# A change to a kernel

A Trainium2 kernel in raw Bass. Each change is traced through the code before it is run; then its result is given, and at the end why.

## The inputs

From the reference program:

~~~python
kernel_name = 'mk_xattn_ffn_d2_seqx_r4_1cfae7'
~~~

The reference program's inputs, by name, type and shape:

~~~text
x: float32 [4, 512, 512]
ctx_1024: float32 [4, 512, 256]
L0_xattn_Wq: float32 [128, 256]
L0_xattn_bq: float32 [128]
L0_xattn_Wk: float32 [128, 256]
L0_xattn_bk: float32 [128]
L0_ffn_w_router: float32 [512]
L0_ffn_wq: float32 [512, 2048]
L0_ffn_bq: float32 [2048]
L0_ffn_wk: float32 [512, 1024]
L0_ffn_bk: float32 [1024]
L0_ffn_wv: float32 [512, 1024]
L0_ffn_bv: float32 [1024]
L0_ffn_wo: float32 [2048, 512]
L0_ffn_w_gate: float32 [512, 2048]
L0_ffn_w_up: float32 [512, 2048]
L0_ffn_w_down: float32 [2048, 512]
L0_ffn_ln1_w: float32 [512]
L0_ffn_ln2_w: float32 [512]
L1_xattn_Wq: float32 [512, 512]
L1_xattn_bq: float32 [512]
L1_xattn_Wk: float32 [256, 512]
L1_xattn_bk: float32 [512]
L1_xattn_Wv: float32 [256, 512]
L1_xattn_bv: float32 [512]
L1_xattn_Wkv_dca: float32 [256, 1024]
L1_xattn_bkv_dca: float32 [1024]
L1_xattn_qn_w: float32 [32]
L1_xattn_qn_b: float32 [32]
L1_xattn_kn_w: float32 [32]
L1_xattn_kn_b: float32 [32]
L1_xattn_kn_dca_w: float32 [32]
L1_xattn_kn_dca_b: float32 [32]
L1_xattn_Wo: float32 [512, 512]
L1_xattn_bo: float32 [512]
L1_ffn_gate_w: float32 [512, 32]
L1_ffn_w_gate: float32 [32, 512, 352]
L1_ffn_w_up: float32 [32, 512, 352]
L1_ffn_w_down: float32 [32, 352, 512]
L1_ffn_sw_gate: float32 [512, 704]
L1_ffn_sw_up: float32 [512, 704]
L1_ffn_sw_down: float32 [704, 512]
~~~

## The kernel

This version passes the check below. Parts that the changes do not touch are left out, as marked.

~~~python
import math
from contextlib import ExitStack
import numpy as np
import concourse.bass as bass
from concourse import mybir
F32 = mybir.dt.float32
F32R = mybir.dt.float32r
I32 = mybir.dt.int32
U32 = mybir.dt.uint32
ALU = mybir.AluOpType
ACT = mybir.ActivationFunctionType
AX = mybir.AxisListType
P = 128
B, S, D = 4, 512, 512
TOK = B * S
NT = TOK // P
# ... lines 17 to 25 left out
    return stack.enter_context(nc.sbuf_tensor(name, shape, dt, side="right"))
def sems(nc, c, prefix, names):
    made = [nc.alloc_semaphore(prefix + n) for n in names.split()]
    c.of_stage += made
    return made
# ... lines 31 to 46 left out
def load_constants(nc, c):
    with ExitStack() as stack:
        ctx_rows = sbuf(nc, stack, "ctx_rows", [P, 2, JT, CTX])
        const_loaded, ctx_even, ctx_odd, turned, copied = sems(
# ... lines 51 to 80 left out
def map_attention(nc, c):
    with ExitStack() as stack:
# ... lines 83 to 121 left out
        def _(dve):
# ... lines 123 to 148 left out
            def add(b, j):
                dve.wait_ge(mixed, b * JT + j + 1)
                row = c.X[:, b * JT + j, :]
# ... lines 152 to 273 left out
        last = nc.vector.bn_aggr(mv[:, t, :], c.stats[:, t, :])
# ... lines 275 to 277 left out
def token_choice_ffn(nc, c):
# ... lines 279 to 287 left out
    with ExitStack() as kept:
# ... lines 289 to 312 left out
        with ExitStack() as stack:
            hs = sbuf(nc, stack, "b_hs", [P, NT, D])
# ... lines 315 to 332 left out
            slots_found, slots_turned, hot_ready, gathered, hot_turned, chain_dve, gate_ready, gate_exp = sems(
# ... lines 334 to 438 left out
        def rms_turned(stack, pre, row, sq, which):
            ms = sbuf(nc, stack, pre + "ms", [P, GROUPS])
            squared, ms_ready, r_ready, row_ready, turned, hT_ready, chained = sems(
# ... lines 442 to 645 left out
        with ExitStack() as stack:
# ... lines 647 to 654 left out
            chain_dve, diff_ready, spread, landed = sems(nc, c, "b_", "chain3 diff_ready spread landed")
# ... lines 656 to 669 left out
            def _(dve):
# ... lines 671 to 674 left out
                def multiply(n):
                    dve.wait_ge(silu_ready, n + 1)
                    dve.wait_ge(upped, n + 1)
                    for g in range(GROUPS):
                        last = nc.vector.tensor_tensor(mid[:, g, :], act_g[:, g, :], c.bank[2 + g][:], ALU.mult)
                    last.then_inc(mid_ready, 1)
                def low_midT(n):
                    dve.wait_ge(midT_ready, n + 1)
                    for g in range(GROUPS):
                        last = nc.vector.tensor_tensor(midT_low[:, g, :], c.bank[4 + g][:], midT_high[:, g, :].bitcast(F32), ALU.subtract)
                    last.then_inc(midT_low_ready, 1)
# ... lines 686 to 756 left out
            def _(pe):
# ... lines 758 to 780 left out
                def down(n, p):
                    pe.wait_ge(midT_ready, n + 1)
                    pe.wait_ge(piece_low, p + 1)
                    for g in range(GROUPS):
                        for k in range(4):
                            for m, w in enumerate((high, low)):
                                nc.tensor.matmul(c.bank[6 + g][:], midT_high[:, g, k * P:(k + 1) * P], w[p % RING][:, k, :],
                                                 start=(n == 0 and k == 0 and m == 0), stop=False)
                    pe.wait_ge(midT_low_ready, n + 1)
                    for g in range(GROUPS):
                        for k in range(4):
                            last = nc.tensor.matmul(c.bank[6 + g][:], midT_low[:, g, k * P:(k + 1) * P], high[p % RING][:, k, :],
                                                    start=False, stop=(n == PARTS - 1 and k == 3))
                    return last
# ... lines 795 to 814 left out
X_HD = D // X_H
X_LAST = 16
class Scores:
# ... lines 818 to 822 left out
        self.row = [gu_flat[:, n * 2 * S:(n + 1) * 2 * S].rearrange("p (a j d) -> p a j d", a=2, j=JT) for n in range(2)]
# ... lines 824 to 834 left out
        self.rows_loaded, self.turned, self.high_ready, self.exact_ready, self.low_ready = [made[2 * n:2 * n + 2] for n in range(5)]
        self.shifted, self.scored, self.max_ready, self.sel_ready = made[10:]
        self.of_stage = made
        self.first, self.at = c.bank[6], 4
# ... lines 839 to 843 left out
        whole = tile.rearrange("p j (h d) -> p (j h) d", d=X_HD)
# ... lines 845 to 859 left out
    def split(self, act, g, kind):
        act.wait_ge(self.turned[kind], g + 1)
        if g >= 3:
            act.wait_ge(self.shifted, (g - 2) * JT)
        self.nc.scalar.copy(self.high[kind][:, g % 3, :], self.first).then_inc(self.high_ready[kind], 1)
        if g >= 1:
            act.wait_ge(self.low_ready[kind], g)
        self.nc.scalar.copy(self.exact[kind][:], self.first).then_inc(self.exact_ready[kind], 1)
# ... lines 868 to 890 left out
    def find_max(self, dve, g, n):
# ... lines 892 to 894 left out
        to = self.nmax[g % 2][:, j, h * X_HD:(h + 2) * X_HD].rearrange("p (h e) -> p h e", e=X_HD)
        self.nc.vector.reduce_max(to[:, :, 1], banks[:, :, S - X_LAST:S], AX.X, negate=True)
        self.nc.vector.reduce_max(to[:, :, 0], banks[:, :, 0:S - X_LAST], AX.X, negate=True).then_inc(self.max_ready, 1)
def project_heads(nc, c):
# ... lines 899 to 901 left out
    with ExitStack() as stack:
# ... lines 903 to 922 left out
        q_loaded, loaded, kv_loaded, affine_loaded, var_ready, rstd_ready, rows_ready, rows_turned, rowsT_ready, ctx_ready = sems(
            nc, c, "x_", "q_loaded loaded kv_loaded affine_loaded var_ready rstd_ready rows_ready rows_turned rowsT_ready ctx_ready")
        q_weights_ready, kv_weights_ready, q_done, kv_done, q_copied, k_copied, hvar_ready, hrstd_ready, squared, dve_chain = sems(
            nc, c, "x_", "q_weights_ready kv_weights_ready q_done kv_done q_copied k_copied hvar_ready hrstd_ready squared dve_chain")
        q_scaled, k_scaled, zeroed, stored_even, stored_odd, sel_loaded = sems(
# ... lines 928 to 936 left out
        def _(sp):
# ... lines 938 to 961 left out
            for b in range(B):
                for tile, name, ready in ((v[:, b % 2], "d_xv", k_copied), (q[b % 2][:], "d_xq", q_scaled), (k[b % 2][:], "d_xk", k_scaled)):
                    if b == B - 1 and ready is not k_copied:
                        continue
                    sp.wait_ge(ready, (b + 1) * (JT if ready is k_copied else 1))
# ... lines 967 to 971 left out
            for g in range(2):
                for turned in early.turned:
                    sp.wait_ge(turned, g + 1)
# ... lines 975 to 1143 left out
E_ = 32
TOPK = 6
EG = 4
EPG = E_ // EG
M = 352
SLOT_TILES = TOK * TOPK // P + E_
# ... lines 1150 to 1159 stand in the diff
    c.hs = sbuf(nc, stack, "f_hs", [P, NT, ROW])
    c.mv = sbuf(nc, stack, "f_mv", [P, NT, 2])
    c.rstd = sbuf(nc, stack, "f_rstd", [P, NT])
    c.index = sbuf(nc, stack, "f_index", [P, NT, 8], U32)
    c.w_gate = sbuf(nc, stack, "f_w_gate", [P, CC, E_])
    c.iota = sbuf(nc, stack, "f_iota", [P, E_])
# ... lines 1166 to 1181 left out
    c.hot_flat = c.arena[:, at:at + TOPK * NT * E_]
# ... lines 1183 to 1196 left out
        of = slice(lo, hi)
# ... lines 1198 to 1209 left out
        this, other = self.best.unsqueeze(3).broadcast_to(among), self.best.unsqueeze(2).broadcast_to(among)
# ... lines 1211 to 1247 left out
def context_attention(nc, c):
# ... lines 1249 to 1256 left out
    with ExitStack() as stack:
# ... lines 1258 to 1276 left out
        const_loaded, w_loaded, zeros_set, zeros_stored, nmax_set, blank_set, v_even, v_odd = sems(
            nc, c, "y_", "const_loaded w_loaded zeros_set zeros_stored nmax_set blank_set v_even v_odd")
        nmax_turned, nmaxT_ready, exp_ready, added_two, added_three = sems(
            nc, c, "y_", "nmax_turned nmaxT_ready exp_ready added_two added_three")
        summed, sums_ready, inverted, scales_ready, main_valued, last_valued, main_scaled, last_scaled = sems(
            nc, c, "y_", "summed sums_ready inverted scales_ready main_valued last_valued main_scaled last_scaled")
        mixed, out_ready, added = sems(nc, c, "y_", "mixed out_ready added")
        stats_ready, var_ready, rstd_ready, rows_ready, rows_turned, rowsT_ready, gated, logitsT_ready, logits_turned, exped = sems(
            nc, c, "y_", "stats_ready var_ready rstd_ready rows_ready rows_turned rowsT_ready gated logitsT_ready logits_turned exped")
        choice_loaded, set_loaded, choice_chain, weighed = sems(nc, c, "y_", "choice_loaded set_loaded choice_chain weighed")
        k_squared, k_var_ready, k_rstd_ready, q_scaled, k_scaled, q_stored, k_stored = sems(
# ... lines 1288 to 1293 left out
        turned, exact_ready, low_ready = early.turned, early.exact_ready, early.low_ready
# ... lines 1295 to 1299 left out
        def _(sp):
# ... lines 1301 to 1317 left out
            for g in range(GROUPS):
                if g == GPB - 1:
                    for ready, name, tile, landed in ((q_scaled, "d_xq", mixedT[1], q_stored), (k_scaled, "d_xk", w_o, k_stored)):
                        sp.wait_ge(ready, 1)
                        sp.dma_start(c.dram[name][B - 1].rearrange("(j p) d -> p j d", p=P), tile[:]).then_inc(landed, 16)
# ... lines 1323 to 1325 left out
                if 2 <= g and g + 2 < GROUPS:
                    for kind in range(2):
                        sp.wait_ge(turned[kind], g + 1)
                    early.load_rows(sp, g + 2)
                for n in range(blanks * g // 12, blanks * (g + 1) // 12) if g < 12 else ():
                    sp.dma_start(blank[n], zeros[:].unsqueeze(1).broadcast_to((P, JT, ROW))).then_inc(zeros_stored, 16)
# ... lines 1332 to 1334 left out
                if 4 <= g < 12:
                    sp.dma_start(blank_y[LEAST + g - 4], zeros[:, 0:D].unsqueeze(1).broadcast_to((P, JT, D))).then_inc(zeros_stored, 16)
            for kind in range(2):
                sp.wait_ge(turned[kind], GROUPS)
                sp.wait_ge(low_ready[kind], GROUPS)
            sp.dma_start(c.gu_in[:, :, 0:M], c.dram["L1_ffn_sw_gate"][:, 0:M].rearrange("(k p) n -> p k n", p=P)).then_inc(set_loaded, 16)
            sp.dma_start(c.gu_in[:, :, M:2 * M], c.dram["L1_ffn_sw_up"][:, 0:M].rearrange("(k p) n -> p k n", p=P)).then_inc(set_loaded, 16)
            sp.wait_ge(inverted, GROUPS)
            sp.dma_start(c.d_in[:, 0:2, :], c.dram["L1_ffn_sw_down"][0:2 * P, :].rearrange("(k p) n -> p k n", p=P)).then_inc(set_loaded, 16)
            sp.dma_start(c.d_in[0:M - 2 * P, 2, :], c.dram["L1_ffn_sw_down"][2 * P:M, :]).then_inc(set_loaded, 16)
# ... lines 1345 to 1392 left out
        def _(dve):
# ... lines 1394 to 1413 left out
            def add_out(t):
                dve.wait_ge(out_ready, t + 1)
                nc.vector.tensor_tensor(c.X[:, t, :], c.X[:, t, :], OUT[t], ALU.add).then_inc(added, 1)
# ... lines 1417 to 1419 left out
            first = Choice(nc, chain, c, 0, NT - JT)
# ... lines 1421 to 1495 left out
            first.weigh().then_inc(weighed, 1)
# ... lines 1497 to 1551 left out
        def _(pe):
# ... lines 1553 to 1645 left out
            for g in range(GROUPS):
                ahead, behind = g + 1 < GROUPS, g >= 1
# ... lines 1648 to 1717 left out
def routed_ffn(nc, c):
# ... lines 1719 to 1723 left out
    with ExitStack() as stack:
        hs, gu_in, d_in, iota, part, steps_of = c.hs, c.gu_in, c.d_in, c.iota, c.part, c.steps_of
        hot, member, members_before = c.hot, c.member, c.members_before
        slots = sbuf(nc, stack, "f_slots", [P, TOPK, NT], U32)
        tile_set = sbuf(nc, stack, "f_tile_set", [1, P], I32)
        tiles_through = sbuf(nc, stack, "f_tiles_through", [1, E_ + TOPK], I32)
# ... lines 1730 to 1737 stand in the diff
        rowT_low = [sbuf(nc, stack, f"e_rowT_low{n}", [P, CC, P], F32R) for n in range(2)]
        silu = [sbuf(nc, stack, f"e_silu{n}", [P, M]) for n in range(2)]
        mid = [sbuf(nc, stack, f"e_mid{n}", [P, M]) for n in range(2)]
# ... lines 1741 to 1743 left out
        tri, expert_diag, tile_expert = spare[:, 0:P], spare[:, P:2 * P], spare[:, 2 * P:3 * P]
        slotsf = spare[:, 3 * P:3 * P + TOPK * NT].rearrange("p (k t) -> p k t", k=TOPK)
        place, work = [c.rowsT[:, n, :].rearrange("p (t e) -> p t e", t=NT) for n in range(2)]
# ... lines 1747 to 1749 left out
        over = c.pair2.rearrange("p t a b -> p (t a b)")
        tiles = sbuf(nc, stack, "r_tiles", [P, E_])
        through = sbuf(nc, stack, "r_through", [P, E_])
        first_slot = sbuf(nc, stack, "r_first_slot", [P, E_])
        expert_of = sbuf(nc, stack, "r_expert_of", [P, 1])
        small = sbuf(nc, stack, "r_small", [P, E_])
        members_ready, counted, expert_ready, expert_turned, dve_chain, slots_ready, table_ready, ones_set, tri_loaded = sems(
            nc, c, "r_", "members_ready counted expert_ready expert_turned dve_chain slots_ready table_ready ones_set tri_loaded")
        weights_ready, counts_taken, choice_ready = sems(nc, c, "r_", "weights_ready counts_taken choice_ready")
        scattered = sems(nc, c, "e_", " ".join(f"scattered{n}" for n in range(SCATTERS)))
        gathered = sems(nc, c, "e_", " ".join(f"gathered{n}" for n in range(GATHERS)))
# ... lines 1761 to 1766 stand in the diff
        row_turned, blocks_turned, rowT_high_ready, rowT_low_ready, gate_done, up_done, silu_ready, mid_ready, mid_turned = sems(
# ... lines 1768 to 1773 stand in the diff
        block = stack.enter_context(nc.Block())
        G, U, XT, HT, Y = [c.bank[0], c.bank[1]], [c.bank[2], c.bank[3]], c.bank[4], c.bank[5], [c.bank[6], c.bank[7]]
        ASKED = [U[n][:, M:M + TOPK] for n in range(2)]
# ... lines 1777 to 1784 stand in the diff
                              sorted_blocks[:, tile, :, r * P:(r + 1) * P]).then_inc(row_loaded[place], 16)
            eng.dma_start(side[place].unsqueeze(1), sorted_tiles[:, tile, D:ROW]).then_inc(row_loaded[place], 16)
        LANDED = 16 * (P // BLOCK + 1)
        @block.sync
        def _(sp):
            def load(n, order, gate, up, down):
                sp.wait_ge(gate_split, n)
                sp.dma_start(gu_in[:, :, 0:M], gate.rearrange(order, p=P)).then_inc(gate_loaded, 16)
                sp.wait_ge(up_split, n)
                sp.dma_start(gu_in[:, :, M:2 * M], up.rearrange(order, p=P)).then_inc(up_loaded, 16)
                sp.wait_ge(down_split, n)
                sp.dma_start(d_in[:, 0:2, :], down[0:2 * P, :].rearrange("(k p) n -> p k n", p=P)).then_inc(down_loaded, 16)
                sp.dma_start(d_in[0:LAST_M, 2, :], down[2 * P:M, :]).then_inc(down_loaded, 16)
            def shared(n):
                half = slice(n * M, (n + 1) * M)
                load(n, "(k p) n -> p k n", c.dram["L1_ffn_sw_gate"][:, half], c.dram["L1_ffn_sw_up"][:, half], c.dram["L1_ffn_sw_down"][half, :])
            def expert(e):
                load(e + 2, "(p k) n -> p k n", *(c.dram[w][bass.ds(e, 1)].rearrange("a k n -> (a k) n")
                              for w in ("L1_ffn_w_gate", "L1_ffn_w_up", "L1_ffn_w_down")))
            sp.dma_start(tri[:], c.dram["i_tri"]).then_inc(tri_loaded, 16)
# ... lines 1805 to 1819 stand in the diff
        def _(pool):
            def arrived(sem, n):
                pool.wait_ge(sem, n)
                pool.nop().then_inc(arrivals_seen, 1)
# ... lines 1824 to 1830 left out
            def split(n, par, place, done=None):
                if done is not None:
                    pool.wait_ge(up_done, done)
                arrived(gate_loaded, 16 * n)
                nc.gpsimd.tensor_copy(gu_high[:, par, :, 0:M], gu_in[:, :, 0:M]).then_inc(high_ready, 1)
                arrived(up_loaded, 16 * n)
                nc.gpsimd.tensor_copy(gu_high[:, par, :, M:2 * M], gu_in[:, :, M:2 * M]).then_inc(high_ready, 1)
                pool.wait_ge(high_ready, 3 * place + 1)
                nc.gpsimd.tensor_tensor(gu_low[:, par, :, 0:M], gu_in[:, :, 0:M], gu_high[:, par, :, 0:M].bitcast(F32),
                                        ALU.subtract).then_inc(gate_split, 1)
                pool.wait_ge(high_ready, 3 * place + 2)
                nc.gpsimd.tensor_tensor(gu_low[:, par, :, M:2 * M], gu_in[:, :, M:2 * M],
                                        gu_high[:, par, :, M:2 * M].bitcast(F32), ALU.subtract).then_inc(up_split, 1)
                if done is not None:
                    pool.wait_ge(down_done, done)
                arrived(down_loaded, 32 * n)
                split_down(par, 3 * place + 3)
# ... lines 1848 to 1850 left out
            for k in range(TOPK):
                pool.wait_ge(slots_ready, k + 1)
                for t in range(NT):
                    n = NT * k + t
                    if n >= SCATTERS:
                        pool.wait_ge(scattered[n % SCATTERS], 16 * (n // SCATTERS))
# ... lines 1857 to 1870 stand in the diff
                                                 bass.IndirectOffsetOnAxis(ap=slots[:, k, t:t + 1], axis=0),
                                                 compute_op=ALU.add).then_inc(gathered[n % GATHERS], 16)
# ... lines 1873 to 1886 stand in the diff
                    (down_loaded, down_split, 32, [(d_in[:, 0:2, :], d_high[:, par, 0:2, :], d_low[:, par, 0:2, :]),
                                                   (d_in[0:LAST_M, 2, :], d_high[0:LAST_M, par, 2, :], d_low[0:LAST_M, par, 2, :])]))
# ... lines 1889 to 1897 stand in the diff
            def silus(i, par):
# ... lines 1899 to 1908 stand in the diff
            def copy_midT(i):
                act.wait_ge(mid_turned, i + 1)
                nc.scalar.copy(midT_high[:, 0:2, :], HT[:, 0:2 * P].rearrange("p (k n) -> p k n", k=2))
# ... lines 1912 to 1918 stand in the diff
                    copy_midT(i - 1)
                if more:
                    copy_rowT(i + 1, 1 - par)
            def routed_steps(i, place, fills, loads=True, stores=True, more=True):
                par = place % 2
                if more:
                    copy_blocks(i + 1, 1 - par)
                    copy_asked(1 - par, (place + 1) % ROWS, fills)
                silus(i, par)
                copy_midT(i - 1)
                if loads:
                    load(i, place)
                if stores:
                    store(i - 2, par)
            def high_part(n, p):
                arrived, _, amount, parts = pieces(n % 2)[p]
                if n > 0:
                    act.wait_ge(arrived, amount * n)
# ... lines 1937 to 1943 left out
            for i in range(NT + 2):
                steps(i, i % 2, old=(i > 0))
                if SECOND_SPLIT <= i < SECOND_SPLIT + 3:
                    high_part(1, i - SECOND_SPLIT)
            act.wait_ge(up_done, NT)
# ... lines 1949 to 1969 stand in the diff
            link = chain.link
            def low_rowT(i, par):
                dve.wait_ge(rowT_high_ready, i + 1)
                nc.vector.tensor_tensor(rowT_low[par][:], XT.rearrange("p (k n) -> p k n", k=CC),
                                        rowT_high[par][:].bitcast(F32), ALU.subtract).then_inc(rowT_low_ready, 1)
            def turn_blocks(i, place, loads):
                dve.wait_ge(rowT_low_ready, i)
                dve.wait_ge(row_loaded[place], LANDED * loads)
                nc.vector.transpose(XT.rearrange("p (n k b) -> p n k b", k=CC, b=BLOCK),
                                    row[place].rearrange("p (n b k) -> p n k b", k=CC, b=BLOCK)).then_inc(blocks_turned, 1)
            def low_blocks(i, par):
                dve.wait_ge(rowT_high_ready, i + 1)
                nc.vector.tensor_tensor(rowT_low[par][:].rearrange("p k (n b) -> p k n b", b=BLOCK),
                                        XT.rearrange("p (n k b) -> p k n b", k=CC, b=BLOCK),
# ... lines 1984 to 1991 stand in the diff
                dve.wait_ge(midT_high_ready, i + 1)
                nc.vector.tensor_tensor(midT_low[:, 0:2, :], HT[:, 0:2 * P].rearrange("p (k n) -> p k n", k=2),
                                        midT_high[:, 0:2, :].bitcast(F32), ALU.subtract)
                nc.vector.tensor_tensor(midT_low[0:LAST_M, 2, :], HT[0:LAST_M, 2 * P:3 * P],
                                        midT_high[0:LAST_M, 2, :].bitcast(F32), ALU.subtract).then_inc(midT_low_ready, 1)
            def multiply(i, par, taken=None):
                dve.wait_ge(silu_ready, i + 1)
                dve.wait_ge(up_done, i + 1)
                if taken is None:
                    nc.vector.tensor_tensor(mid[par][:], silu[par][:], U[par][:, 0:M], ALU.mult).then_inc(mid_ready, 1)
                else:
                    dve.wait_ge(weight_taken, taken)
                    nc.vector.scalar_tensor_tensor(mid[par][:], silu[par][:], row_weight[par][:], U[par][:, 0:M],
                                                   ALU.mult, ALU.mult).then_inc(mid_ready, 1)
            def copy_y(i, par, stored=None):
                dve.wait_ge(down_done, i + 1)
                if stored is not None:
                    dve.wait_ge(y_stored[par], stored)
                nc.vector.tensor_copy(y[par][:], Y[par]).then_inc(y_copied, 1)
            def add_y(i, par):
                dve.wait_ge(down_done, i + 1)
                if i >= NT:
# ... lines 2014 to 2019 stand in the diff
                for whole, high, low in parts:
                    last = nc.vector.tensor_tensor(low, whole, high.bitcast(F32), ALU.subtract)
                last.then_inc(split, 1)
# ... lines 2023 to 2029 stand in the diff
                    add_y(i - 1, (i - 1) % 2)
            def routed_steps(i, place, fills, more=True):
                par = place % 2
                if more:
                    turn_blocks(i + 1, (place + 1) % ROWS, fills)
# ... lines 2035 to 2041 stand in the diff
                link(nc.vector.memset(members_before[:, 0, :], 0.0))
# ... lines 2043 to 2045 left out
            def lay_out_tiles():
                dve.wait_ge(counted, 1)
                nc.vector.tensor_copy(place[:].rearrange("p t e -> p (t e)"), PLACES)
# ... lines 2049 to 2063 left out
                nc.vector.tensor_scalar(expert_diag[:], c.ident[:], expert_of[:], None, ALU.mult).then_inc(expert_ready, 1)
# ... lines 2065 to 2067 left out
            def place_rows():
                link(nc.vector.tensor_tensor(place[:], place[:], first_slot[:].unsqueeze(1).broadcast_to(wide), ALU.add))
                link(nc.vector.tensor_tensor(place[:], place[:], member, ALU.mult))
            def find_slots(k):
                link(nc.vector.scalar_tensor_tensor(work[:], rank, float(k + 1), place[:], ALU.is_equal, ALU.mult))
# ... lines 2073 to 2080 stand in the diff
            link(nc.vector.memset(not_first, 1.0))
            link(nc.vector.memset(not_first[:, :, 0:1], 0.0))
            low_part(0, 0)
            low_rowT(0, 0)
# ... lines 2085 to 2114 left out
                if SECOND_SPLIT <= i < SECOND_SPLIT + 3:
                    low_part(1, i - SECOND_SPLIT)
# ... lines 2117 to 2144 stand in the diff
                pe.wait_ge(members_ready, 1)
                flat, before = member.rearrange("p t e -> p (t e)"), members_before.rearrange("p t e -> p (t e)")
                pe.wait_ge(y_copied, COUNTED - 1)
                nc.tensor.matmul(PLACES, tri[:], flat, start=True, stop=False)
                nc.tensor.matmul(PLACES, ones[:], before, start=False, stop=True)
                pe.wait_ge(y_copied, COUNTED)
                nc.tensor.matmul(TOTALS, ones[:], small[:], start=True, stop=True).then_inc(counted, 1)
            def turn_experts():
                pe.wait_ge(expert_ready, 1)
                pe.wait_ge(y_copied, PLACED - 1)
# ... lines 2155 to 2161 stand in the diff
                for k in range(ME):
                    n = cuts[k + 1] - cuts[k]
                    last = nc.tensor.transpose(HT[0:n, k * P:(k + 1) * P], mid[par][:, cuts[k]:cuts[k + 1]], c.ident[:])
# ... lines 2165 to 2177 left out
            def down(i, par, e, before=None):
                buffer = e % 2
                pe.wait_ge(midT_high_ready, i + 1)
                pe.wait_ge(down_split, e + 1)
                if before is not None:
                    pe.wait_ge(y_copied, before)
                for k in range(ME):
                    n = cuts[k + 1] - cuts[k]
                    for m, w in enumerate((d_high, d_low)):
                        nc.tensor.matmul(Y[par].unsqueeze(1), midT_high[0:n, k, :], w[0:n, bass.ds(buffer, 1), k, :],
                                         start=(k == 0 and m == 0), stop=False)
                pe.wait_ge(midT_low_ready, i + 1)
                for k in range(ME):
                    n = cuts[k + 1] - cuts[k]
                    last = nc.tensor.matmul(Y[par].unsqueeze(1), midT_low[0:n, k, :], d_high[0:n, bass.ds(buffer, 1), k, :],
# ... lines 2193 to 2200 stand in the diff
                    pe.wait_ge(mid_ready, used)
                buffer = e % 2
# ... lines 2203 to 2210 stand in the diff
                    pe.wait_ge(also, 1)
                following = set_of(ahead) if ahead is not None else None
                if old is not None:
# ... lines 2214 to 2220 stand in the diff
            for i in range(1, COUNTED + 1):
                shared_tile(i)
            pe.wait_ge(tri_loaded, 16)
            pe.wait_ge(ones_set, 1)
            count_members()
# ... lines 2226 to 2245 stand in the diff
    c.out = out
    c.of_stage = []
    with ExitStack() as stack:
        c.X = sbuf(nc, stack, "X", [P, NT, D])
        c.ident = sbuf(nc, stack, "ident", [P, P])
# ... lines 2251 to 2254 left out
        half_set, = sems(nc, c, "g_", "half_set")
# ... lines 2256 to 2277 left out
def shape_tables():
# ... lines 2279 to 2284 left out
    first, second = p[:, None] % X_HD == 0, p[:, None] % X_HD == 1
    half = np.arange(X_HD)[None, :] >= X_HD // 2
# ... lines 2287 to 2318 left out
~~~

## The check

Each version is built for the chip and then run in the instruction-level simulator with its race detector on. The run must end, and the outputs must be finite and agree with the reference within bounds. A version can fail by a data race, a semaphore race, a deadlock, NaN or inf, wrong values, a read of memory that it has not written, or a refusal by the build. The simulator fills memory that was never written with NaN and refuses most reads of bytes that still belong to an earlier tile.

## Change 1, to the kernel above

~~~diff
--- before.py
+++ after.py
@@ -1150,10 +1150,14 @@
 ROUTED_TILES = SLOT_TILES - 1
 SHARED_TILES = 2 * NT
 TILES = SHARED_TILES + ROUTED_TILES
+LATE = 8
+R0 = SHARED_TILES - LATE
+R1 = R0 + ROUTED_TILES
+LATE_SET = E_ + 2
 ROW = D + 2 * TOPK
 BLOCK = 32
 ROWS = 4
-SCATTERS = 2
+SCATTERS = 4
 GATHERS = 4
 BETWEEN = 3
 def hold_routing(nc, c, stack):
@@ -1730,8 +1734,8 @@
         ones = sbuf(nc, stack, "e_ones", [P, P])
         gu_high, gu_low = [sbuf(nc, stack, f"e_gu_{part}", [P, 2, CC, 2 * M], F32R) for part in ("high", "low")]
         d_high, d_low = [sbuf(nc, stack, f"e_d_{part}", [P, 2, ME, D], F32R) for part in ("high", "low")]
-        row = [hs[:, n, 0:D] for n in range(ROWS)]
-        side = [hs[:, n, D:ROW] for n in range(ROWS)]
+        row = [c.hot_flat[:, (n + 1) * D:(n + 2) * D] for n in range(ROWS)]
+        side = [c.hot_flat[:, (ROWS + 1) * D + n * 2 * TOPK:(ROWS + 1) * D + (n + 1) * 2 * TOPK] for n in range(ROWS)]
         picked = [sbuf(nc, stack, f"e_picked{n}", [P, TOPK]) for n in range(2)]
         row_weight = [sbuf(nc, stack, f"e_row_weight{n}", [P, 1]) for n in range(2)]
         rowT_high = [sbuf(nc, stack, f"e_rowT_high{n}", [P, CC, P], F32R) for n in range(2)]
@@ -1761,6 +1765,7 @@
         row_loaded = sems(nc, c, "e_", " ".join(f"row_loaded{n}" for n in range(ROWS)))
         y_even, y_odd, asked_copied, weight_taken, x_stored, set_high = sems(
             nc, c, "e_", "y_even y_odd asked_copied weight_taken x_stored set_high")
+        late_added, = sems(nc, c, "e_", "late_added")
         y_stored = [y_even, y_odd]
         gate_loaded, up_loaded, down_loaded, arrivals_seen, high_ready, gate_split, up_split, down_split = sems(
             nc, c, "e_", "gate_loaded up_loaded down_loaded arrivals_seen high_ready gate_split up_split down_split")
@@ -1768,6 +1773,12 @@
             nc, c, "e_", "row_turned blocks_turned rowT_high_ready rowT_low_ready gate_done up_done silu_ready mid_ready mid_turned")
         midT_high_ready, midT_low_ready, down_done, y_copied = sems(
             nc, c, "e_", "midT_high_ready midT_low_ready down_done y_copied")
+        def token_of(i):
+            return NT - LATE + i - R1 if i >= R1 else i % NT
+        def turned(i):
+            return R0 + i - R1 + 1 if i >= R1 else i + 1
+        def gathered_last(m):
+            return NT * (TOPK - 1) + m
         sorted_tiles = c.dram["d_sorted"].rearrange("(t p) d -> p t d", p=P)
         sorted_blocks = c.dram["d_sorted"].rearrange("(t n b) d -> b t n d", n=P // BLOCK, b=BLOCK)
         y_tiles = c.dram["d_y"].rearrange("(t p) d -> p t d", p=P)
@@ -1777,8 +1788,8 @@
         COUNTED, PLACED = 2, 4
         PLACES, TOTALS, EXPERTS = Y[COUNTED % 2], Y[1 - COUNTED % 2][:, 0:E_], Y[PLACED % 2][:, 0:P]
         PE_LOOP = 8
-        LOOP_END = (TILES - 1) // PE_LOOP
-        QUAD_END = (TILES - 1 - ROWS) // ROWS
+        LOOP_END = (R1 - 1) // PE_LOOP
+        QUAD_END = (R1 - 1 - ROWS) // ROWS
         def load_row(eng, tile, place):
             for r in range(P // BLOCK):
                 eng.dma_start(row[place][r * BLOCK:(r + 1) * BLOCK, :].rearrange("b (n q) -> b n q", n=P // BLOCK).unsqueeze(1),
@@ -1805,15 +1816,24 @@
             shared(1)
             for e in range(2):
                 expert(e)
-            for landed in scattered:
-                sp.wait_ge(landed, NT * TOPK // SCATTERS * 16)
-            sp.wait_ge(row_turned, NT + ROWS)
-            for n in range(ROWS):
-                load_row(sp, slice(n, n + 1), n)
+            sp.wait_ge(slots_ready, TOPK)
+            for j in range(TOPK):
+                for landed in scattered:
+                    sp.wait_ge(landed, NT * (j + 1) // SCATTERS * 16)
+                if j >= ROWS:
+                    sp.wait_ge(weight_taken, j - ROWS + 1)
+                    sp.wait_ge(blocks_turned, j - ROWS + 1)
+                load_row(sp, slice(j, j + 1), j % ROWS)
             with sp.Fori(2, E_) as e:
                 expert(e)
-            for t in range(NT):
-                sp.wait_ge(gathered[t % GATHERS], 16 * ((NT * (TOPK - 1) + t) // GATHERS + 1))
+            half = slice(M, 2 * M)
+            load(LATE_SET, "(k p) n -> p k n", c.dram["L1_ffn_sw_gate"][:, half], c.dram["L1_ffn_sw_up"][:, half], c.dram["L1_ffn_sw_down"][half, :])
+            for m in range(NT):
+                t = (m - LATE) % NT
+                if m < LATE:
+                    sp.wait_ge(late_added, m + 1)
+                else:
+                    sp.wait_ge(gathered[m % GATHERS], 16 * (gathered_last(m) // GATHERS + 1))
                 sp.dma_start(c.out.rearrange("b (j p) d -> p (b j) d", p=P)[:, t, :], c.X[:, t, :]).then_inc(x_stored, 16)
             sp.wait_ge(x_stored, 16 * NT)
         @block.gpsimd
@@ -1857,14 +1877,15 @@
                     nc.gpsimd.indirect_dma_start(c.dram["d_sorted"], bass.IndirectOffsetOnAxis(ap=slots[:, k, t:t + 1], axis=0),
                                                  hs[:, t, :], None).then_inc(scattered[n % SCATTERS], 16)
             pool.wait_ge(table_ready, 1)
-            split(3, 1, 0, SHARED_TILES)
+            split(3, 1, 0, R0)
             def expert_done(e):
-                return pool.value_load(tiles_through[0:1, e:e + 1], min_val=1, max_val=TILES)
+                return pool.value_load(tiles_through[0:1, e:e + 1], min_val=1, max_val=R1)
             def gather(numbers):
                 for n in numbers:
-                    k, t = divmod(n, NT)
-                    if t == 0:
-                        arrived(y_copied, pool.value_load(tiles_through[0:1, E_ + k:E_ + k + 1], min_val=SHARED_TILES, max_val=TILES + 2))
+                    k, m = divmod(n, NT)
+                    t = (m - LATE) % NT
+                    if m == 0:
+                        arrived(y_copied, pool.value_load(tiles_through[0:1, E_ + k:E_ + k + 1], min_val=R0, max_val=R1 + 2))
                     if n >= GATHERS:
                         pool.wait_ge(gathered[n % GATHERS], 16 * (n // GATHERS))
                     nc.gpsimd.indirect_dma_start(c.X[:, t, :], None, c.dram["d_y"],
@@ -1873,14 +1894,14 @@
                 return n
             with pool.Fori(2, E_ // 2 - 1) as n:
                 for par in range(2):
-                    done = pool.value_load(tiles_through[0:1, bass.ds(n * 2 + (par - 4), 1)], min_val=1, max_val=TILES)
+                    done = pool.value_load(tiles_through[0:1, bass.ds(n * 2 + (par - 4), 1)], min_val=1, max_val=R1)
                     split(n * 2 + par, par, n * 2 + (par - 3), done)
             for e in range(E_ - 4, E_):
                 split(e + 2, e % 2, e - 1, expert_done(e - 2))
-                if e < E_ - 1:
-                    last = gather(range(BETWEEN * (e - E_ + 4), BETWEEN * (e - E_ + 5)))
-                    pool.wait_ge(gathered[last % GATHERS], 16 * (last // GATHERS + 1))
-            gather(range(BETWEEN * 3, NT * TOPK))
+                last = gather(range(BETWEEN * (e - E_ + 4), BETWEEN * (e - E_ + 5)))
+                pool.wait_ge(gathered[last % GATHERS], 16 * (last // GATHERS + 1))
+            split(LATE_SET, LATE_SET % 2, LATE_SET - 3, expert_done(E_ - 2))
+            gather(range(BETWEEN * 4, NT * TOPK))
         def pieces(par):
             return ((gate_loaded, gate_split, 16, [(gu_in[:, :, 0:M], gu_high[:, par, :, 0:M], gu_low[:, par, :, 0:M])]),
                     (up_loaded, up_split, 16, [(gu_in[:, :, M:2 * M], gu_high[:, par, :, M:2 * M], gu_low[:, par, :, M:2 * M])]),
@@ -1889,9 +1910,9 @@
         @block.scalar
         def _(act):
             def load(i, place):
-                act.wait_ge(weight_taken, i - SHARED_TILES + 1)
-                act.wait_ge(blocks_turned, i - SHARED_TILES + 1)
-                load_row(act, bass.ds(i + ROWS - SHARED_TILES, 1), place)
+                act.wait_ge(weight_taken, i - R0 + 1)
+                act.wait_ge(blocks_turned, i - R0 + 1)
+                load_row(act, bass.ds(i + ROWS - R0, 1), place)
             def copy_asked(par, place, loads):
                 act.wait_ge(row_loaded[place], LANDED * loads)
                 nc.scalar.copy(ASKED[par], side[place][:, TOPK:2 * TOPK]).then_inc(asked_copied, 1)
@@ -1899,10 +1920,10 @@
                 act.wait_ge(gate_done, i + 1)
                 nc.scalar.activation(silu[par][:], G[par][:, 0:M], ACT.Silu).then_inc(silu_ready, 1)
             def copy_rowT(i, par):
-                act.wait_ge(row_turned, i + 1)
+                act.wait_ge(row_turned, turned(i))
                 nc.scalar.copy(rowT_high[par][:], XT.rearrange("p (k n) -> p k n", k=CC)).then_inc(rowT_high_ready, 1)
             def copy_blocks(i, par):
-                act.wait_ge(blocks_turned, i - SHARED_TILES + 1)
+                act.wait_ge(blocks_turned, i - R0 + 1)
                 act.wait_ge(up_done, i - 1)
                 nc.scalar.copy(rowT_high[par][:].rearrange("p k (n b) -> p k n b", b=BLOCK),
                                XT.rearrange("p (n k b) -> p k n b", k=CC, b=BLOCK)).then_inc(rowT_high_ready, 1)
@@ -1912,7 +1933,7 @@
                 nc.scalar.copy(midT_high[0:LAST_M, 2, :], HT[0:LAST_M, 2 * P:3 * P]).then_inc(midT_high_ready, 1)
             def store(i, par):
                 act.wait_ge(y_copied, i + 1)
-                act.dma_start(y_tiles[:, bass.ds(i - SHARED_TILES, 1), :], y[par][:].unsqueeze(1)).then_inc(y_stored[par], 16)
+                act.dma_start(y_tiles[:, bass.ds(i - R0, 1), :], y[par][:].unsqueeze(1)).then_inc(y_stored[par], 16)
             def steps(i, par, old=True, more=True):
                 silus(i, par)
                 if old:
@@ -1949,21 +1970,24 @@
             act.wait_ge(down_done, NT)
             for p in range(3):
                 high_part(2, p)
-            for i in range(NT + 2, SHARED_TILES - 1):
+            for i in range(NT + 2, R0 - 1):
                 steps(i, i % 2)
-            steps(SHARED_TILES - 1, 1, more=False)
-            copy_blocks(SHARED_TILES, 0)
+            steps(R0 - 1, 1, more=False)
+            copy_blocks(R0, 0)
             copy_asked(0, 0, 1)
-            for i in range(SHARED_TILES, SHARED_TILES + ROWS):
-                routed_steps(i, i % ROWS, (i + 1 - SHARED_TILES) // ROWS + 1, stores=(i >= SHARED_TILES + 2))
-            with act.Fori(SHARED_TILES // ROWS + 1, QUAD_END) as n:
+            for i in range(R0, R0 + ROWS):
+                routed_steps(i, i % ROWS, (i + 1 - R0) // ROWS + 1, loads=(i + ROWS - R0 >= TOPK), stores=(i >= R0 + 2))
+            with act.Fori(R0 // ROWS + 1, QUAD_END) as n:
                 for q in range(ROWS):
-                    routed_steps(n * ROWS + q, q, n + ((q + 1) // ROWS + 1 - SHARED_TILES // ROWS))
-            for i in range(QUAD_END * ROWS, TILES):
-                routed_steps(i, i % ROWS, (i + 1 - SHARED_TILES) // ROWS + 1, loads=(i + ROWS < TILES), more=(i + 1 < TILES))
+                    routed_steps(n * ROWS + q, q, n + ((q + 1) // ROWS + 1 - R0 // ROWS))
+            for i in range(QUAD_END * ROWS, R1):
+                routed_steps(i, i % ROWS, (i + 1 - R0) // ROWS + 1, loads=(i + ROWS < R1), more=(i + 1 < R1))
+            copy_rowT(R1, R1 % 2)
+            for i in range(R1, TILES):
+                steps(i, i % 2, more=(i + 1 < TILES))
+                if i < R1 + 2:
+                    store(i - 2, i % 2)
             copy_midT(TILES - 1)
-            for i in range(TILES - 2, TILES):
-                store(i, i % 2)
         @block.vector
         def _(dve):
             chain = Chain(dve, dve_chain)
@@ -1984,8 +2008,8 @@
                                         rowT_high[par][:].bitcast(F32).rearrange("p k (n b) -> p k n b", b=BLOCK),
                                         ALU.subtract).then_inc(rowT_low_ready, 1)
             def take_weight(i, par, place):
-                expert = tile_expert[:, bass.ds(i - SHARED_TILES, 1)]
-                dve.wait_ge(asked_copied, i - SHARED_TILES + 1)
+                expert = tile_expert[:, bass.ds(i - R0, 1)]
+                dve.wait_ge(asked_copied, i - R0 + 1)
                 nc.vector.scalar_tensor_tensor(picked[par][:], ASKED[par], expert, side[place][:, 0:TOPK],
                                                ALU.is_equal, ALU.mult, accum_out=row_weight[par][:]).then_inc(weight_taken, 1)
             def low_midT(i):
@@ -2014,6 +2038,11 @@
                     dve.wait_ge(y_copied, i - NT + 1)
                 x = c.X[:, i % NT, :]
                 nc.vector.tensor_tensor(x, x, Y[par], ALU.add).then_inc(y_copied, 1)
+            def hold_y(i, par):
+                dve.wait_ge(down_done, i + 1)
+                if i < R1 + 2:
+                    dve.wait_ge(y_stored[par], 16 * ((i - 2 - R0) // 2 + 1))
+                nc.vector.tensor_copy(hs[:, token_of(i), 0:D], Y[par]).then_inc(y_copied, 1)
             def low_part(n, p):
                 dve.wait_ge(set_high, 3 * n + p + 1)
                 _, split, _, parts = pieces(n % 2)[p]
@@ -2023,7 +2052,7 @@
             def shared_steps(i):
                 if i > 0:
                     low_midT(i - 1)
-                if i + 1 < SHARED_TILES:
+                if i + 1 < R0:
                     low_rowT(i + 1, (i + 1) % 2)
                 multiply(i, i % 2)
                 if i > 0:
@@ -2035,7 +2064,7 @@
                     take_weight(i + 1, 1 - par, (place + 1) % ROWS)
                     low_blocks(i + 1, 1 - par)
                 low_midT(i - 1)
-                multiply(i, par, i - SHARED_TILES + 1)
+                multiply(i, par, i - R0 + 1)
             wide = (P, NT, E_)
             last_batch = Choice(nc, chain, c, NT - JT, NT)
             def add_before():
@@ -2073,8 +2102,8 @@
                 link(nc.vector.reduce_sum(slotsf[:, k, :], work[:], AX.X))
                 nc.vector.tensor_copy(slots[:, k, :], slotsf[:, k, :]).then_inc(slots_ready, 1)
             def write_tables():
-                nc.vector.tensor_scalar(tiles_through[:, 0:E_], through[0:1, :], float(SHARED_TILES), None, ALU.add)
-                nc.vector.tensor_scalar(tiles_through[:, E_:E_ + TOPK], through[0:1, E_ - TOPK:E_], float(SHARED_TILES + 2), None, ALU.add)
+                nc.vector.tensor_scalar(tiles_through[:, 0:E_], through[0:1, :], float(R0), None, ALU.add)
+                nc.vector.tensor_scalar(tiles_through[:, E_:E_ + TOPK], through[0:1, E_ - TOPK:E_], float(R0 + 2), None, ALU.add)
                 dve.wait_ge(expert_turned, 1)
                 nc.vector.tensor_scalar(tile_expert[:], EXPERTS, -2.0, None, ALU.add).then_inc(choice_ready, 1)
                 nc.vector.tensor_copy(tile_set[:], EXPERTS[0:1, :]).then_inc(table_ready, 1)
@@ -2117,28 +2146,41 @@
             for p in range(3):
                 low_part(2, p)
             dve.wait_ge(choice_ready, 1)
-            for i in range(NT + 2, SHARED_TILES):
+            for i in range(NT + 2, R0):
                 shared_steps(i)
-            turn_blocks(SHARED_TILES, 0, 1)
-            take_weight(SHARED_TILES, 0, 0)
-            low_blocks(SHARED_TILES, 0)
-            routed_steps(SHARED_TILES, 0, 1)
-            add_y(SHARED_TILES - 1, 1)
-            for i in range(SHARED_TILES + 1, SHARED_TILES + ROWS):
-                routed_steps(i, i % ROWS, (i + 1 - SHARED_TILES) // ROWS + 1)
-                copy_y(i - 1, (i - 1) % 2, 16 if i == SHARED_TILES + 3 else None)
-            with dve.Fori(SHARED_TILES // ROWS + 1, QUAD_END) as n:
+            turn_blocks(R0, 0, 1)
+            take_weight(R0, 0, 0)
+            low_blocks(R0, 0)
+            routed_steps(R0, 0, 1)
+            add_y(R0 - 1, 1)
+            for i in range(R0 + 1, R0 + ROWS):
+                routed_steps(i, i % ROWS, (i + 1 - R0) // ROWS + 1)
+                copy_y(i - 1, (i - 1) % 2, 16 if i == R0 + 3 else None)
+            with dve.Fori(R0 // ROWS + 1, QUAD_END) as n:
                 for q in range(ROWS):
-                    routed_steps(n * ROWS + q, q, n + ((q + 1) // ROWS + 1 - SHARED_TILES // ROWS))
-                    copy_y(n * ROWS + q - 1, 1 - q % 2, 16 * (n * 2 + (q - 1) // 2 - SHARED_TILES // 2))
-            for i in range(QUAD_END * ROWS, TILES):
-                routed_steps(i, i % ROWS, (i + 1 - SHARED_TILES) // ROWS + 1, more=(i + 1 < TILES))
-                copy_y(i - 1, (i - 1) % 2, 16 * ((i - 1 - SHARED_TILES) // 2))
+                    routed_steps(n * ROWS + q, q, n + ((q + 1) // ROWS + 1 - R0 // ROWS))
+                    copy_y(n * ROWS + q - 1, 1 - q % 2, 16 * (n * 2 + (q - 1) // 2 - R0 // 2))
+            for i in range(QUAD_END * ROWS, R1):
+                routed_steps(i, i % ROWS, (i + 1 - R0) // ROWS + 1, more=(i + 1 < R1))
+                if i + 1 == R1:
+                    low_rowT(R1, R1 % 2)
+                copy_y(i - 1, (i - 1) % 2, 16 * ((i - 1 - R0) // 2))
+            for i in range(R1, TILES):
+                low_midT(i - 1)
+                if i + 1 < TILES:
+                    low_rowT(i + 1, (i + 1) % 2)
+                multiply(i, i % 2)
+                if i == R1:
+                    copy_y(R1 - 1, (R1 - 1) % 2, 16 * ((R1 - 1 - R0) // 2))
+                else:
+                    hold_y(i - 1, (i - 1) % 2)
             low_midT(TILES - 1)
-            copy_y(TILES - 1, (TILES - 1) % 2, 16 * ((TILES - 1 - SHARED_TILES) // 2))
-            for i in (TILES - 1, TILES - 2):
-                dve.wait_ge(y_stored[i % 2], 16 * ((i - SHARED_TILES) // 2 + 1))
-                dve.nop().then_inc(y_copied, 1)
+            hold_y(TILES - 1, (TILES - 1) % 2)
+            dve.wait_ge(y_copied, TILES)
+            for m in range(LATE):
+                dve.wait_ge(gathered[m % GATHERS], 16 * (gathered_last(m) // GATHERS + 1))
+                x = c.X[:, NT - LATE + m, :]
+                nc.vector.tensor_tensor(x, x, hs[:, NT - LATE + m, 0:D], ALU.add).then_inc(late_added, 1)
         @block.tensor
         def _(pe):
             def count_members():
@@ -2155,7 +2197,7 @@
                 nc.tensor.matmul(EXPERTS, ones[:], expert_diag[:], start=True, stop=True).then_inc(expert_turned, 1)
             def turn_row(i):
                 for k in range(CC):
-                    last = nc.tensor.transpose(XT[:, k * P:(k + 1) * P], hs[:, i % NT, k * P:(k + 1) * P], c.ident[:])
+                    last = nc.tensor.transpose(XT[:, k * P:(k + 1) * P], hs[:, token_of(i), k * P:(k + 1) * P], c.ident[:])
                 last.then_inc(row_turned, 1)
             def turn_mid(i, par):
                 pe.wait_ge(mid_ready, i + 1)
@@ -2193,8 +2235,8 @@
                                             start=False, stop=(k == ME - 1))
                 last.then_inc(down_done, 1)
             def set_of(i):
-                return pe.value_load(tile_set[0:1, bass.ds(i - SHARED_TILES, 1)], min_val=2, max_val=E_ + 1)
-            def tile(i, par, e, old, turns=False, used=None, before=None, also=None, ahead=None):
+                return pe.value_load(tile_set[0:1, bass.ds(i - R0, 1)], min_val=2, max_val=E_ + 1)
+            def tile(i, par, e, old, turns=None, used=None, before=None, also=None, ahead=None):
                 pe.wait_ge(rowT_high_ready, i + 1)
                 pe.wait_ge(gate_split, e + 1)
                 if used is not None:
@@ -2203,8 +2245,8 @@
                 product(G[par], par, buffer, 0, i + 1).then_inc(gate_done, 1)
                 if old is not None:
                     turn_mid(i - 1, 1 - par)
-                if turns:
-                    turn_row(i + 1)
+                if turns is not None:
+                    turn_row(turns)
                 pe.wait_ge(up_split, e + 1)
                 product(U[par], par, buffer, M).then_inc(up_done, 1)
                 if also is not None:
@@ -2214,7 +2256,7 @@
                     down(i - 1, 1 - par, old, before)
                 return following
             def shared_tile(i, also=None):
-                tile(i, i % 2, i // NT, (i - 1) // NT if i > 0 else None, turns=(i + 1 < SHARED_TILES),
+                tile(i, i % 2, i // NT, (i - 1) // NT if i > 0 else None, turns=(i + 1 if i + 1 < R0 else None),
                      used=(i - 1 if i >= 2 else None), before=(i - 2 if i >= 3 else None), also=also)
             turn_row(0)
             shared_tile(0)
@@ -2226,20 +2268,24 @@
             for i in range(COUNTED + 1, PLACED + 1):
                 shared_tile(i, also=counts_taken)
             turn_experts()
-            for i in range(PLACED + 1, SHARED_TILES):
+            for i in range(PLACED + 1, R0):
                 shared_tile(i, also=table_ready)
-            def routed_tiles(first, many, old):
+            def routed_tiles(first, many, old, turns=None):
                 e = set_of(first)
                 for q in range(many):
                     following = tile(first + q, q % 2, e, old, used=first + (q - 1), before=first + (q - 2),
-                                     ahead=(first + (q + 1) if q + 1 < many else None))
+                                     turns=(turns if q + 1 == many else None), ahead=(first + (q + 1) if q + 1 < many else None))
                     e, old = following, e
-            routed_tiles(SHARED_TILES, PE_LOOP, 1)
-            with pe.Fori(SHARED_TILES // PE_LOOP + 1, LOOP_END) as n:
+                return old
+            routed_tiles(R0, PE_LOOP, 1)
+            with pe.Fori(R0 // PE_LOOP + 1, LOOP_END) as n:
                 routed_tiles(n * PE_LOOP, PE_LOOP, set_of(n * PE_LOOP - 1))
-            routed_tiles(LOOP_END * PE_LOOP, TILES - LOOP_END * PE_LOOP, set_of(LOOP_END * PE_LOOP - 1))
+            last = routed_tiles(LOOP_END * PE_LOOP, R1 - LOOP_END * PE_LOOP, set_of(LOOP_END * PE_LOOP - 1), turns=R1)
+            for i in range(R1, TILES):
+                tile(i, i % 2, LATE_SET, last if i == R1 else LATE_SET, turns=(i + 1 if i + 1 < TILES else None),
+                     used=i - 1, before=i - 2)
             turn_mid(TILES - 1, (TILES - 1) % 2)
-            down(TILES - 1, (TILES - 1) % 2, set_of(TILES - 1), TILES - 2)
+            down(TILES - 1, (TILES - 1) % 2, LATE_SET, TILES - 2)
 def build(nc, aps, out):
     c = Core()
     c.dram = aps
~~~

### Trace

1. Diff, in order.
- Constants: NT=16, SLOT_TILES=96+32=128, ROUTED_TILES=127, TILES=159, R0=24, R1=151, LATE_SET=34. SCATTERS goes 2→4.
- `row`/`side` move from `hs` to `c.hot_flat`. `late_added`, `token_of`, `turned` and `gathered_last` are new.
- LOOP_END=18, QUAD_END=36.
- SP: six row loads staged by scatter, a load of set 34, and output in order t=8..15, 0..7.
- Pool: `split(3)` done at 24, rotated gathers, `split(34)`.
- Activation: indices based on R0, loads skipped for i=24,25, late `steps` with the two last stores.
- Vector: R0 bases, `hold_y` into `hs`, final adds.
- PE: `token_of`, `turns` as an index, late tiles 151..158.

2. Bounds of the new rows. `hot_flat` holds 6·16·32=3072 floats. Rows cover 512..2559 and sides 2560..2607, so both fit. Could the loads overwrite live routing data? SP waits `slots_ready, TOPK`; the sixth increment sits on the last `find_slots` copy, after the Vector reads of `rank` and `place`. PE's read of `member` precedes `counted`. The definitions of `spare`, `y` and `rank` are left out, so overlap with them cannot be decided here.

3. Staged scatters. n=16k+t. Pool waits for scatter n−4 on the same semaphore before issuing n, so each counter has one DMA outstanding. SP's threshold 64(j+1) therefore means choices 0..j have landed, with no mixed increments.
Does tile j need only choices ≤j? `not_first` with a zero at e=0 suggests that `rank` counts chosen experts in expert order. The gather table agrees: choice k waits for `through[26+k]`. A row of expert e then has choice ≤e, and tile j belongs to expert ≤j when every expert owns a tile. The average is 384 rows, three tiles, per expert.

4. Tiles 6 and 7 come from Activation at i=26 and 27, with no `scattered` wait of their own. At i=26 `copy_blocks(27)` needs `blocks_turned` 4, hence SP's j=3: choices 0..3 landed. Tile 6 needs more only if experts 0..3 fill at most six tiles. At i=27 the same path gives j=4, and at i=28 j=5, covering all scatters. PE also delays: the first tile of set 3 needs `gate_split` 4, issued by Pool after the scatters. This is a data-dependent gap, improbable at three tiles per expert. Scatters still running write other rows. The earlier kernel already overlaps indirect gathers of `d_y` with stores, and indirect scatters with each other, and passes, so overlap by whole tensor is not what is judged.

5. Refills. SP j=4 waits `weight_taken` and `blocks_turned` ≥1, j=5 ≥2. These readers are `turn_blocks` and `take_weight`, and `copy_asked` precedes the latter. Activation loads tile 6 to place 2, tile 7 to place 3, and tile 8 at i=28 after `weight_taken` 5, itself after the second fill of place 0. `row_loaded` increments therefore stay ordered. The last load, i=146, fetches tile 126. SP reaches j=5 without needing set 4, so it closes no cycle with PE.

6. Handover into routed tiles. Tiles 16..23 use set 1 on tokens 0..7. `split(3,1,0,24)` waits `up_done` and `down_done` 24, the last users of buffer 1. `turn_blocks(24)` waits `rowT_low_ready` 24. `copy_y(26)` waits 16 (store 24), and the loop trip n=7,q=0 gives 16·(14−1−12)=16 for tile 27, which needs store 25.

7. Handover to late tiles. PE: 24..31, 32..143, then 144..150. Tile 150 waits for its low rows inside its G product, so both readers of XT have finished when it calls `turn_row(151)`, the 25th turn; `turned(151)`=25. `rowT_high[1]` was last read by tile 149, earlier in PE's completion order; the Trainium skill's TensorE page states that matmuls start and end in program order. `token_of(151)`=8. `routed_tiles` returns the last tile's set through `old`, correct for `down(150)`. Tile 151 waits `mid_ready` 150, and `down(150)` waits `y_copied` 149, which frees Y[0] from tile 148.

8. Could the engines block at 150..152? Activation does `copy_midT(149)`, `store(148)`, `copy_rowT(151)`. Vector does `low_midT(149)`, `multiply(150)`, `low_rowT(151)`, `copy_y(149)`. PE's turn 151 comes before `down(149)`, and both peers can feed it. At 151 Activation runs silu, midT 150, rowT 152, store 149; Vector's `low_rowT(152)` follows PE's turn inside tile 151. Nothing cycles.

9. Stores against gathers. `hold_y(151)` waits 16·63: parity 1 stored 25..149, 63 tiles. `hold_y(152)` waits 16·64: parity 0 stored 24..150, 64 tiles. Activation issues these at i=151,152, before Vector's waits at i=152,153. Hence `y_copied` 153 implies every store, matching the table maximum R1+2.

10. Weights. SP's load 34 waits `gate_split` 34, supplied by set 33. Pool expects 16·34 gate arrivals and 32·34 down arrivals, place 31, parity 0; set 32 (expert 30) used that buffer, and `expert_done(30)` covers it. PE waits `gate_split` 35. The three more gathers before it are n=9..11, still choice 0, with no later `y_copied` threshold, so Pool does not wait on late tiles.

11. `hold_y(i)` writes `hs[:, token_of(i)]`. `down_done` i+1 follows PE's turn of that token. Scatters that read it finished before SP's j=5 load, whose data Vector consumed. The bytes are SBUF fp32, legal beside one PSUM input.

12. Final adds. Gather m maps to t=(m−8)%16, so m=0..7 are tokens 8..15, exactly `NT-LATE+m`. For m=0 the last gather is n=80, the 21st on its semaphore: 336. Pool serialises each semaphore. `y_copied` 159 orders Vector's own `hs` reads. SP outputs t=8+m after `late_added` m+1; m=8..15 wait for gathers 88..95 and output t=0..7. Every token gets second-half work once: 0..7 early, 8..15 late.

13. Weighing. No printed line yields a certain fault. The riskiest access is the early read of `d_sorted`, closed by the cumulative `scattered` waits and the expert-ordered choice, with tiles 6 and 7 leaning on expert sizes. Hidden aliases of `hot_flat` remain the other uncertainty. The forecast is a pass.

Verdict before the run: it passes the check (chance of passing: 77 in 100).

### Result

The version passed the check. It also gave the right result on a Trainium2 chip.

## Why change 1 passed

A near version failed with a data race:

~~~text
RaceCondition: Single-core race (core 0)
WRITE(f_hs) without proper synchronization with prior op READ(f_hs) that updates e_scattered0 to 336, but this WRITE only waited on e_scattered0 >= 64 since its last clear or decrement (40 increments before that are not counted). Both are SDMA packets (numbered per (queue, engine) ring, over the whole run, in the order their producers registered them): prior is packets on SWDGE queue 0 (qPoolDynamic) engines 0,1,2,3,4,5,6,7,8,9,10,11,12,13,14,15 (#80 on engine 0); current is packets on HWDGE queue of SP (qSPDynamicHW) engines 0,1,2,3,4,5,6,7,8,9,10,11,12,13,14,15 (#216 on engine 0): different  [cut]
[cut]
~~~

From that version to this one:

~~~diff
--- before.py
+++ after.py
@@ -1735,6 +1735,6 @@
         gu_high, gu_low = [sbuf(nc, stack, f"e_gu_{part}", [P, 2, CC, 2 * M], F32R) for part in ("high", "low")]
         d_high, d_low = [sbuf(nc, stack, f"e_d_{part}", [P, 2, ME, D], F32R) for part in ("high", "low")]
-        row = [hs[:, n, 0:D] for n in range(ROWS)]
-        side = [hs[:, n, D:ROW] for n in range(ROWS)]
+        row = [c.hot_flat[:, (n + 1) * D:(n + 2) * D] for n in range(ROWS)]
+        side = [c.hot_flat[:, (ROWS + 1) * D + n * 2 * TOPK:(ROWS + 1) * D + (n + 1) * 2 * TOPK] for n in range(ROWS)]
         picked = [sbuf(nc, stack, f"e_picked{n}", [P, TOPK]) for n in range(2)]
         row_weight = [sbuf(nc, stack, f"e_row_weight{n}", [P, 1]) for n in range(2)]
@@ -1817,5 +1817,5 @@
             for e in range(2):
                 expert(e)
-            sp.wait_ge(row_turned, NT + ROWS)
+            sp.wait_ge(slots_ready, TOPK)
             for j in range(TOPK):
                 for landed in scattered:
~~~

The place where it could most easily have broken is the early row load. SP now loads tile j once `sp.wait_ge(landed, NT * (j + 1) // SCATTERS * 16)` holds, while Pool still scatters later choices from `hs[:, t, :]`. For j=0 that threshold is 64 on each semaphore.

In the near version `row[0]` was `hs[:, 0, 0:D]`. The message pairs SP's WRITE(f_hs), which waited only for `e_scattered0 >= 64`, with a READ(f_hs) that raises it to 336. That is increment 21 on semaphore 0, n=80: choice 5, token tile 0, the last scatter reading the same tile. Before the change the bytes were shared too, but SP waited for all 96 scatters (768 on each of two semaphores) and `row_turned`.

Here `row` and `side` are views of `c.hot_flat`, so the loads no longer overwrite the scatter source. `row_turned` guarded PE's reads of `hs`; the new destination needs Vector finished with the routing data, and `sp.wait_ge(slots_ready, TOPK)` supplies that. Vector's later `hold_y` into `hs` comes after all scatters, through SP's j=5 load. The deciding rule, that an SDMA write on a different queue must wait for the completion of the read it overwrites, comes from the message. The DMA page also makes completion semaphores the ordering between DMAs.

The trace in hindsight. The forecast was right. Steps 2 and 11 decide it: the new rows span 512 to 2559 and the sides 2560 to 2607 of 3072, and `hs` is written again only after the scatters. The trace never says that the old `hs` rows would have met scatters still reading them, which is the risk the near run shows. 

Step 2 leaves the aliases of `hot_flat` open, and step 3 guesses the expert order from `not_first`. The pass and the chip result settle both for these inputs. Step 4's gap for tiles 6 and 7 depends on expert sizes; other inputs were not run. Step 4 also leans partly on the earlier kernel passing.

To carry over. When a full completion wait is split into staged waits, check whether each early DMA's destination is still the source of the DMAs not yet awaited, and whether a moved buffer's new bytes have their last readers covered by a wait.
